# Adaptive layer-norm transformer with block-subset attention and mixture of experts

A Trainium2 kernel in raw Bass, and a series of changes to it. Each change is traced through the code, then its result is given.

The kernel embeds four sequences in a first batch loop, runs six layers of attention and feed-forward over each in a nested layer and batch loop, and ends with a final norm, a gate and expert layers. Five engine programs run side by side: sync issues most transfers, PE fills the two-slot PSUM `ring`, `acc` and `red`, ACT drains the ring in the layer loop and applies the functions, the vector engine handles maxima, norms and residuals, and Pool sums attention denominators and subset sums of the values. SBUF buffers such as `k_t`, `q_t` and the planes of `tmp` are reused for several purposes within one pass. Counting semaphores order the accesses, with most counts derived from `it`, `b`, the unit `u` or the half `t`. Each layer norm runs in two halves of 512 columns through `ln_mean`, `ln_centre`, `ln_square`, `ln_variance`, `ln_rstd`, `ln_norm` and `ln_affine`.

## The inputs

The reference program's inputs, by name, type and shape:

~~~text
L0_attn_x: float32 [4, 1024, 128]
L0_attn_Wq: float32 [6, 128, 128]
L0_attn_bq: float32 [6, 128]
L0_attn_Wk: float32 [6, 128, 128]
L0_attn_bk: float32 [6, 128]
L0_attn_Wv: float32 [6, 128, 128]
L0_attn_bv: float32 [6, 128]
L0_attn_Wo: float32 [6, 128, 128]
L0_attn_bo: float32 [6, 128]
L0_attn_W1: float32 [6, 128, 512]
L0_attn_b1: float32 [6, 512]
L0_attn_W2: float32 [6, 512, 128]
L0_attn_b2: float32 [6, 128]
L0_attn_ln1_g: float32 [6, 128]
L0_attn_ln1_b: float32 [6, 128]
L0_attn_ln2_g: float32 [6, 128]
L0_attn_ln2_b: float32 [6, 128]
L0_attn_lnf_g: float32 [128]
L0_attn_lnf_b: float32 [128]
L0_ffn_w_gate: float32 [16, 128]
L0_ffn_w1_e: float32 [16, 64, 128]
L0_ffn_w3_e: float32 [16, 64, 128]
L0_ffn_w2_e: float32 [16, 128, 64]
L0_ffn_w1_s: float32 [128, 128]
L0_ffn_w3_s: float32 [128, 128]
L0_ffn_w2_s: float32 [128, 128]
L0_c: float32 [4, 128]
L0_wmod: float32 [128, 768]
~~~

## The kernel

This version passes the check below. Parts that the changes do not touch are left out, as marked.

~~~python
from contextlib import ExitStack
import concourse.bass as bass
from concourse import mybir
F32 = mybir.dt.float32
ALU = mybir.AluOpType
ACT = mybir.ActivationFunctionType
AX_X = mybir.AxisListType.X
LAYERS, BATCH, SEQ, D, HEADS, HID = 6, 4, 1024, 128, 16, 512
HD = D // HEADS
LO = 8
BITS = 7
BLOCKS = SEQ // LO
HALF = SEQ // 2
ITERS = LAYERS * BATCH
FCH = HID // D
EPS = 1e-5
NEG = -1e30
SCALE = float(1.0 / (HD ** 0.5))
EXPERTS, GROUPS, EF = 16, 4, 64
MCH = 9
TILES = BATCH * SEQ // 128
def key_order():
    def by_size(j):
        return (bin(j).count("1"), j)
    return sorted(range(BLOCKS // 2), key=by_size), sorted(range(BLOCKS // 2, BLOCKS), key=by_size)
def placement():
    low, high = key_order()
    out, col = [], 0
    for js in (low, high):
        col = (col + HALF - 1) // HALF * HALF
        for j in js:
            n = LO << (BITS - bin(j).count("1"))
            out.append((j, col, n))
            col += n
    return out, col
PLACE, SCORE_COLS = placement()
UNIT = 2 * HALF
SUNITS = (SCORE_COLS + UNIT - 1) // UNIT
GAP = (sum(n for j, _, n in PLACE if j < BLOCKS // 2),
# ... lines 40 to 47 left out
    def runs(held):
        out = []
        for k in range(BITS - 1, -1, -1):
            kind = "fix" if (j >> k & 1 or k in held) else "free"
            val = held.get(k, 0)
            if out and out[-1][0] == kind and kind == "free":
                out[-1][1] += 1
            elif out and out[-1][0] == kind:
                out[-1] = [kind, out[-1][1] + 1, out[-1][2] * 2 + val]
            else:
                out.append([kind, 1, val])
        return out
    def strided(rs):
        free = [r for r in rs if r[0] == "free"]
        return len(free) - (1 if rs[-1][0] == "free" else 0)
# ... lines 63 to 80 left out
def view_queries(ap, rs):
    names, sizes, index = [], {}, [slice(None)]
    for q, (kind, bits, val) in enumerate(rs):
        names.append(f"r{q}")
        sizes[f"r{q}"] = 1 << bits
        index.append(slice(None) if kind == "free" else val)
    v = ap.rearrange("p (" + " ".join(names) + " l) -> p " + " ".join(names) + " l", l=LO, **sizes)
    return v[tuple(index) + (slice(None),)]
def view_block(ap, rs):
    free = [(f"r{q}", 1 << bits) for q, (kind, bits, _) in enumerate(rs) if kind == "free"]
    names = " ".join(n for n, _ in free)
    return ap.rearrange(f"p ({names} l) -> p {names} l", l=LO, **dict(free))
def adaln_kernel(nc, x_t, pe_t, wa, wb, lnf, c_t, wmod, w_gate, we1, we3, we2,
                 ident_c, ones_c, mean_c, neg_c, cnt_c, floor_c, tri_c, ind_c,
                 h_dram, v_dram, out):
    with ExitStack() as ctx:
        def sb(name, shape):
            return ctx.enter_context(nc.sbuf_tensor(name, shape, F32))
        def sem(name):
            return ctx.enter_context(nc.semaphore(name))
        ring = ctx.enter_context(nc.psum_tensor("ring", [128, 2, UNIT], F32))
        acc = ctx.enter_context(nc.psum_tensor("acc", [128, SEQ], F32))
        red = ctx.enter_context(nc.psum_tensor("red", [128, SEQ], F32))
        diag = sb("diag", [128, 3, 128, BLOCKS // 2])
        score = sb("score", [128, SCORE_COLS])
        h_in = sb("h_in", [128, SEQ])
        q_t = sb("q_t", [128, SEQ])
        k_t = sb("k_t", [128, SEQ])
        tmp = sb("tmp", [128, 4, SEQ])
        n_t = tmp[:, 0, :]
        n_rev = tmp[:, 1, :]
# ... lines 112 to 114 left out
        h_sq = tmp[:, 0, :]
        wa_s = sb("wa_s", [128, 3 * D + 3])
        wb_s = sb("wb_s", [128, D + 2 * HID + 6 + FCH])
        ident = sb("ident", [128, 128])
        ones_b = sb("ones_b", [128, 128])
        mean_w = sb("mean_w", [128, 128])
        neg = sb("neg", [128, LO])
        cnt = sb("cnt", [128, SEQ])
        floor = sb("floor", [128, 1])
        m_tok = sb("m_tok", [128, BLOCKS])
        mod = sb("mod", [128, 6, BATCH])
        cur = sb("cur", [128, 6])
        lnf_s = sb("lnf_s", [128, 2])
        eps = sb("eps", [128, 1])
        one = sb("one", [128, 1])
        bq, bk, bv = (wa_s[:, 3 * D + i:3 * D + i + 1] for i in range(3))
        wo = wb_s[:, 0:D]
        w1 = wb_s[:, D:D + HID].rearrange("p (c n) -> p c n", c=FCH)
        w2 = wb_s[:, D + HID:D + 2 * HID].rearrange("p (c n) -> p c n", c=FCH)
        vec = D + 2 * HID
        bo, b2, g1, be1, g2, be2 = (wb_s[:, vec + i:vec + i + 1] for i in range(6))
        b1 = [wb_s[:, vec + 6 + c:vec + 7 + c] for c in range(FCH)]
        s_wmod = score[:, 0:6 * D].rearrange("p (m n) -> p m n", m=6)
        s_c = score[:, 6 * D:6 * D + BATCH]
        s_sig = score[:, 6 * D + BATCH:6 * D + 2 * BATCH]
        s_sgn = score[:, 6 * D + 2 * BATCH:6 * D + 4 * BATCH]
        s_pe_view = score[:, 2 * UNIT:3 * UNIT]
# ... lines 142 to 209 left out
        s_lstd = sem("ln_rstd_ready")
        s_lnorm = sem("ln_normed")
        s_lout = sem("ln_output_ready")
        s_gelu = sem("gelu_ready")
        s_w1 = sem("ffn_up_done")
        s_w2 = sem("ffn_down_ready")
        s_x2 = sem("residual_ready")
        s_x2st = sem("residual_copied")
        s_gate = sem("gate_product_ready")
        s_gexp = sem("gate_exp_ready")
        s_gv = sem("gate_vector_steps")
        s_ctp = sem("combine_transposed")
        s_ctc = sem("combine_copied")
        s_gu = sem("expert_up_ready")
        s_cb = sem("combine_spread")
        s_sg = sem("expert_silu_ready")
        s_act = sem("expert_hidden_ready")
        s_hvs = sem("expert_hidden_steps")
        s_eo = sem("expert_out_ready")
        s_od = sem("expert_out_copied")
        s_out = sem("out_stored")
        block = ctx.enter_context(nc.Block())
        MOD_STEPS, GATE_STEPS = 4, 1
        PRE_LN, ITER_LN = 2 * BATCH, 4
        K_U, Q_U, V_U = (0, 1), (2,), (3,)
        S_U = 4
        G_U = S_U + SUNITS
        RING = G_U + 4
        assert RING % 2 == 0 and UNIT == SEQ
        def unit_spans(u):
            out = []
            for _, col, n in in_unit(u):
                if out and out[-1][1] == col - u * UNIT:
                    out[-1][1] += n
                else:
                    out.append([col - u * UNIT, col - u * UNIT + n])
            return out
        def chain(engine, signal, start=0):
            done = [start]
            def step(ins):
                ins.then_inc(signal, 1)
                done[0] += 1
                engine.wait_ge(signal, done[0])
            step.count = done
            return step
        def units_of_half(half):
            return [p for p in PLACE if (p[0] >= BLOCKS // 2) == half]
        def in_unit(u):
            return [p for p in PLACE if u * UNIT <= p[1] < (u + 1) * UNIT]
        MAXP = [(u, col, off, n, rs) for u in range(SUNITS) for j, col, nj in in_unit(u)
                for off, n, rs in pieces(j, nj)]
        NMAX = len(MAXP)
        @block.sync
        def _(sp):
            for dst, src in ((ident, ident_c), (ones_b, ones_c), (mean_w, mean_c), (neg, neg_c), (cnt, cnt_c),
                             (floor, floor_c), (lnf_s, lnf)):
                sp.dma_start(dst[:], src).then_inc(s_const, 16)
            sp.dma_start(s_c, c_t).then_inc(s_modw, 16)
            sp.dma_start(s_wmod, wmod.rearrange("p (m n) -> p m n", m=6)).then_inc(s_modw, 16)
            sp.dma_start(s_pe_view, pe_t).then_inc(s_modw, 16)
            with sp.Fori(0, BATCH) as b:
                sp.wait_ge(s_pe, b * 2)
                sp.dma_start(h_in[:], x_t[bass.ds(b, 1)].rearrange("a p n -> p (a n)")).then_inc(s_x, 16)
                sp.wait_ge(s_pe, b * 2 + 2)
                sp.dma_start(h_dram[bass.ds(b, 1)].rearrange("a p n -> p (a n)"), q_t[:]).then_inc(s_hst, 16)
            sp.wait_ge(s_hst, 16 * BATCH)
            with sp.Fori(0, LAYERS) as l:
                with sp.Fori(0, BATCH) as b:
                    it = l * BATCH + b
                    sp.wait_ge(s_vst, it * 16)
                    sp.dma_start(wa_s[:], wa[bass.ds(l, 1)].rearrange("a p n -> p (a n)")).then_inc(s_wa, 16)
                    sp.wait_ge(s_hst, it * 16 + 16)
                    sp.wait_ge(s_lcen, it * ITER_LN + PRE_LN - 2)
                    sp.dma_start(h_in[:], h_dram[bass.ds(b, 1)].rearrange("a p n -> p (a n)")).then_inc(s_h, 16)
                    sp.wait_ge(s_lout, it * ITER_LN + PRE_LN)
                    sp.dma_start(wb_s[:], wb[bass.ds(l, 1)].rearrange("a p n -> p (a n)")).then_inc(s_wb, 16)
                    sp.wait_ge(s_zero, 3)
                    sp.wait_ge(s_pv, it)
                    sp.wait_ge(s_free, it * RING + K_U[1] + 1)
                    for h in range(HEADS):
                        p = slice(h * HD, (h + 1) * HD)
                        sp.dma_start(diag[p, 0:2, h * LO:(h + 1) * LO, :],
                                     k_t[p, :].rearrange("p (a l j) -> p a l j", a=2, l=LO)).then_inc(s_kx, 16)
                    sp.wait_ge(s_free, it * RING + V_U[0] + 1)
                    sp.dma_start(v_dram, n_t).then_inc(s_vst, 16)
                    sp.wait_ge(s_vst, it * 16 + 16)
                    for half, slot, s in ((0, 2, s_vx0), (1, 0, s_vx1)):
                        if half:
                            sp.wait_ge(s_sdone, it + 1)
                        for h in range(HEADS):
                            src = v_dram[h * HD:(h + 1) * HD, :].rearrange("d (l j) -> l d j", l=LO)
                            sp.dma_start(diag[h * LO:(h + 1) * LO, slot, h * HD:(h + 1) * HD, :],
                                         src[:, :, half * BLOCKS // 2:(half + 1) * BLOCKS // 2]).then_inc(s, 16)
            sp.wait_ge(s_hst, 16 * (BATCH + ITERS))
            for dst, src in ((e_w1, we1), (e_w3, we3), (e_w2, we2), (e_tri, tri_c), (e_ind, ind_c)):
                sp.dma_start(dst, src).then_inc(s_modw, 16)
            sp.dma_start(e_wg, w_gate).then_inc(s_modw, 16)
            with sp.Fori(0, BATCH) as b:
                sp.wait_ge(s_x2, b * 2)
                sp.dma_start(h_in[:], h_dram[bass.ds(b, 1)].rearrange("a p n -> p (a n)")).then_inc(s_h, 16)
                sp.dma_start(x2[:, bass.ds(b * SEQ, SEQ)], x_t[bass.ds(b, 1)].rearrange("a p n -> p (a n)"))\
                    .then_inc(s_x, 16)
            with sp.Fori(0, BATCH) as b:
                for t in range(2):
                    sp.wait_ge(s_od, b * 4 + 2 * t + 2)
                    sp.dma_start(out[bass.ds(b, 1), :, t * HALF:(t + 1) * HALF].rearrange("a p n -> p (a n)"),
                                 out_s[:, t, :]).then_inc(s_out, 16)
            sp.wait_ge(s_out, 16 * 2 * BATCH)
        @block.tensor
        def _(pe):
            mm = nc.tensor.matmul
            def ln_mean(n, src, t, written):
                cols = slice(t * HALF, (t + 1) * HALF)
                if written is not None:
                    pe.wait_ge(s_lin, written + 1)
                mm(acc[:, cols], mean_w[:], src[:, cols], start=True, stop=True).then_inc(s_lmean, 1)
            def ln_variance(n, t):
                cols = slice(t * HALF, (t + 1) * HALF)
                pe.wait_ge(s_lsq, n + 1)
                mm(red[:, cols], mean_w[:], h_sq[:, cols], start=True, stop=True).then_inc(s_lvar, 1)
            def layer_norm(n, src, written=None):
                for t in range(2):
                    ln_mean(n + t, src, t, None if written is None else written + t)
                for t in range(2):
                    ln_variance(n + t, t)
# ... lines 335 to 338 left out
            last.then_inc(s_modp, 1)
            pe.wait_ge(s_const, 16 * 7)
            pe.wait_ge(s_modv, 1)
            with pe.Fori(0, BATCH) as b:
                pe.wait_ge(s_x, b * 16 + 16)
                layer_norm(b * 2, h_in)
            with pe.Fori(0, LAYERS) as l:
                with pe.Fori(0, BATCH) as b:
                    it = l * BATCH + b
                    def take(u):
                        pe.wait_ge(s_free, it * RING + u - 1) if u else pe.wait_ge(s_free, it * RING)
                        return ring[:, u % 2, :]
                    pe.wait_ge(s_wa, it * 16 + 16)
# ... lines 352 to 362 left out
                    pe.wait_ge(s_kx, it * 256 + 256)
                    pe.wait_ge(s_free, it * RING + Q_U[0] + 1)
                    for u in range(SUNITS):
                        dst = take(S_U + u)
# ... lines 367 to 389 left out
                    for u in range(SUNITS):
                        pe.wait_ge(s_exp, it * SUNITS + u + 1)
                        for j, col, nj in in_unit(u):
# ... lines 393 to 396 left out
                            for top in (0, 1):
                                for off, n, rs in pieces(j, nj, fixed_top=top):
                                    last = mm(view_queries(acc[:], rs), vals,
                                              view_block(score[:, col + off:col + off + n], rs),
                                              start=(j == 0), stop=(j == BLOCKS - 1 or (j == BLOCKS // 2 - 1 and top == 1)),
                                              skip_group_check=True)
                    last.then_inc(s_pv, 1)
                    pe.wait_ge(s_den, it * NMAX + NMAX)
                    pe.wait_ge(s_shift, it * SUNITS + SUNITS)
                    for t in range(2):
# ... lines 407 to 415 left out
                    for t in range(2):
                        pe.wait_ge(s_lout, it * ITER_LN + PRE_LN + t + 1)
                        for p in range(2):
                            dst = take(G_U + 2 * t + p)
# ... lines 420 to 423 left out
                    for t in range(2):
                        pe.wait_ge(s_free, it * RING + G_U + 2 * t + 2)
                        for c in range(FCH):
                            last = mm(acc[:, t * HALF:(t + 1) * HALF], w2[:, c, :], gl[:, t, c, :],
# ... lines 428 to 435 left out
            pe.wait_ge(s_modw, 48 + 96)
            pe.wait_ge(s_lout, base + 4 * BATCH)
            for c in range(TILES):
                last = mm(acc[:, c * EXPERTS:(c + 1) * EXPERTS], hm[:, c * 128:(c + 1) * 128], e_wg,
# ... lines 440 to 451 left out
            with pe.Fori(0, BATCH) as b:
                for t in range(2):
                    for c in range(MCH + 1):
                        if c < MCH:
                            n = 2 * MCH * b + t * MCH + c
                            q = (t * MCH + c) % 2
                            rhs = hm[:, bass.ds(b * SEQ + t * HALF, HALF)]
                            pe.wait_ge(s_act, n - 1 if t or c else n)
                            mm(ring[:, q, 0:HALF], e_w1[:, c, :], rhs, start=True, stop=True)
                            mm(ring[:, q, HALF:UNIT], e_w3[:, c, :], rhs, start=True, stop=True).then_inc(s_gu, 1)
# ... lines 462 to 465 left out
                        if c >= 1:
                            n = 2 * MCH * b + t * MCH + c - 1
                            pe.wait_ge(s_act, n + 1)
                            if c == 1:
                                pe.wait_ge(s_od, b * 4)
                            last = mm(acc[:, t * HALF:(t + 1) * HALF], e_w2[:, c - 1, :],
                                      m_z[:, (t * MCH + c - 1) % 2, :], start=(c == 1), stop=(c == MCH))
                    last.then_inc(s_eo, 1)
        @block.scalar
        def _(act):
            A = nc.scalar.activation
            def ln_square(n, t):
                cols = slice(t * HALF, (t + 1) * HALF)
                act.wait_ge(s_lcen, n + 1)
                A(h_sq[:, cols], k_t[:, cols], ACT.Square).then_inc(s_lsq, 1)
            def ln_rstd(n, t):
                cols = slice(t * HALF, (t + 1) * HALF)
                act.wait_ge(s_lvar, n + 1)
                A(red[:, cols], red[:, cols], ACT.Ln, bias=eps[:]).then_inc(s_lln, 1)
                act.wait_ge(s_lln, n + 1)
                A(red[:, cols], red[:, cols], ACT.Exp, scale=-0.5).then_inc(s_lstd, 1)
            def ln_affine(n, t, dst, g, beta):
                cols = slice(t * HALF, (t + 1) * HALF)
                act.wait_ge(s_lnorm, n + 1)
                A(dst[:, cols] if not isinstance(dst, list) else dst[t], h_sq[:, cols], ACT.Identity,
                  scale=g, bias=beta).then_inc(s_lout, 1)
            def layer_norm(n, dst, g, beta):
                for t in range(2):
                    ln_square(n + t, t)
                for t in range(2):
                    ln_rstd(n + t, t)
                for t in range(2):
                    ln_affine(n + t, t, dst, g, beta)
            act.wait_ge(s_modw, 48)
            A(s_sgn[:, 0:BATCH], s_c, ACT.Exp, scale=-1.0).then_inc(s_silu_e, 1)
            act.wait_ge(s_modv, MOD_STEPS)
            act.wait_ge(s_eps, 2)
            act.wait_ge(s_const, 16 * 7)
            with act.Fori(0, BATCH) as b:
                act.wait_ge(s_lout, b * 2)
                A(cur[:], mod[:, :, bass.ds(b, 1)].rearrange("p m a -> p (m a)"), ACT.Copy).then_inc(s_cur, 1)
                act.wait_ge(s_cur, b + 1)
                act.wait_ge(s_pe, b * 2)
                act.wait_ge(s_hst, b * 16)
                layer_norm(b * 2, q_t, cur[:, 1:2], cur[:, 0:1])
            with act.Fori(0, LAYERS) as l:
                with act.Fori(0, BATCH) as b:
                    it = l * BATCH + b
                    act.wait_ge(s_wa, it * 16 + 16)
                    act.wait_ge(s_hst, it * 16 + 64)
                    for t in range(2):
                        act.wait_ge(s_full, it * RING + K_U[t] + 1)
                        A(k_t[:, t * HALF:(t + 1) * HALF].rearrange("p (l j) -> p j l", l=LO),
                          ring[:, K_U[t] % 2, 0:HALF].rearrange("p (j l) -> p j l", l=LO), ACT.Identity, bias=bk)\
                            .then_inc(s_free, 1)
                    act.wait_ge(s_full, it * RING + Q_U[0] + 1)
                    A(q_t[:], ring[:, Q_U[0] % 2, :], ACT.Identity, bias=bq).then_inc(s_free, 1)
                    act.wait_ge(s_full, it * RING + V_U[0] + 1)
                    A(n_t.rearrange("p (l j) -> p j l", l=LO),
                      ring[:, V_U[0] % 2, :].rearrange("p (j l) -> p j l", l=LO), ACT.Identity, bias=bv)\
                        .then_inc(s_free, 1)
                    for u in range(SUNITS):
                        act.wait_ge(s_full, it * RING + S_U + u + 1)
                        for a, z in unit_spans(u):
                            last = A(score[:, u * UNIT + a:u * UNIT + z], ring[:, (S_U + u) % 2, a:z], ACT.Copy,
                                     scale=SCALE)
                        last.then_inc(s_free, 1)
                    act.wait_ge(s_mb, it + 1)
                    A(e0, red[:], ACT.Exp, scale=-1.0).then_inc(s_e0, 1)
                    for u in range(SUNITS):
                        act.wait_ge(s_shift, it * SUNITS + u + 1)
                        for a, z in unit_spans(u):
                            last = A(score[:, u * UNIT + a:u * UNIT + z], score[:, u * UNIT + a:u * UNIT + z], ACT.Exp)
                        last.then_inc(s_exp, 1)
                    layer_norm(it * ITER_LN + PRE_LN, q_t, g1, be1)
                    act.wait_ge(s_lout, it * ITER_LN + PRE_LN + 2)
                    for t in range(2):
                        for p in range(2):
                            u = G_U + 2 * t + p
                            act.wait_ge(s_full, it * RING + u + 1)
                            for c in range(2):
                                last = A(gl[:, t, 2 * p + c, :], ring[:, u % 2, c * HALF:(c + 1) * HALF], ACT.Gelu,
                                         bias=b1[2 * p + c])
                            last.then_inc(s_free, 1)
                    layer_norm(it * ITER_LN + PRE_LN + 2, q_t, g2, be2)
                    act.wait_ge(s_lout, it * ITER_LN + PRE_LN + ITER_LN)
                    act.dma_start(h_dram[bass.ds(b, 1)].rearrange("a p n -> p (a n)"), q_t[:]).then_inc(s_hst, 16)
            base = PRE_LN + ITERS * ITER_LN
            with act.Fori(0, BATCH) as b:
                act.wait_ge(s_lout, base + b * 4)
                act.wait_ge(s_x2, b * 2)
                A(cur[:], mod[:, :, bass.ds(b, 1)].rearrange("p m a -> p (m a)"), ACT.Copy).then_inc(s_cur, 1)
                act.wait_ge(s_cur, BATCH + b + 1)
                layer_norm(base + b * 4, q_t, lnf_s[:, 0:1], lnf_s[:, 1:2])
                layer_norm(base + b * 4 + 2, [hm[:, bass.ds(b * SEQ + t * HALF, HALF)] for t in range(2)],
                           cur[:, 4:5], cur[:, 3:4])
            act.wait_ge(s_gate, 1)
# ... lines 563 to 566 left out
            with act.Fori(0, BATCH) as b:
                act.wait_ge(s_od, b * 4)
                A(cur[:], mod[:, :, bass.ds(b, 1)].rearrange("p m a -> p (m a)"), ACT.Copy).then_inc(s_cur, 1)
                for t in range(2):
                    for c in range(MCH):
                        n = 2 * MCH * b + t * MCH + c
                        q = (t * MCH + c) % 2
                        act.wait_ge(s_gu, n + 1)
                        act.wait_ge(s_act, n - 1 if t or c else n)
                        A(m_sg[:, q, :], ring[:, q, 0:HALF], ACT.Silu).then_inc(s_sg, 1)
        @block.vector
        def _(dve):
            V = nc.vector
            def ln_centre(n, src, t):
                cols = slice(t * HALF, (t + 1) * HALF)
                dve.wait_ge(s_lmean, n + 1)
                V.tensor_tensor(k_t[:, cols], src[:, cols], acc[:, cols], ALU.subtract).then_inc(s_lcen, 1)
            def ln_norm(n, t):
                cols = slice(t * HALF, (t + 1) * HALF)
                dve.wait_ge(s_lstd, n + 1)
                V.tensor_tensor(h_sq[:, cols], red[:, cols], k_t[:, cols], ALU.mult).then_inc(s_lnorm, 1)
            def layer_norm(n, src):
                for t in range(2):
                    ln_centre(n + t, src, t)
                for t in range(2):
                    ln_norm(n + t, t)
            for a in range(3):
                V.memset(diag[:, a, :, :], 0.0).then_inc(s_zero, 1)
            V.memset(eps[:], EPS).then_inc(s_eps, 1)
            V.memset(one[:], 1.0).then_inc(s_eps, 1)
            mv = chain(dve, s_dv)
            dve.wait_ge(s_silu_e, 1)
            mv(V.tensor_scalar(s_sgn[:, 0:BATCH], s_sgn[:, 0:BATCH], 1.0, None, ALU.add))
            mv(V.reciprocal(s_sgn[:, 0:BATCH], s_sgn[:, 0:BATCH]))
            V.tensor_tensor(s_sig, s_c, s_sgn[:, 0:BATCH], ALU.mult).then_inc(s_silu, 1)
            dve.wait_ge(s_modp, 1)
            V.tensor_copy(mod[:], acc[:, 0:6 * BATCH].rearrange("p (m b) -> p m b", m=6)).then_inc(s_modv, 1)
            dve.wait_ge(s_modv, 1)
            dve.wait_ge(s_silu, 1)
            for m in (1, 4):
                V.tensor_scalar(mod[:, m, :], mod[:, m, :], 1.0, None, ALU.add).then_inc(s_modv, 1)
            for m in (2, 5):
                mv(V.tensor_scalar(s_sgn[:, 0:BATCH], mod[:, m, :], 0.0, 2.0, ALU.is_ge, ALU.mult))
                mv(V.tensor_scalar(s_sgn[:, BATCH:2 * BATCH], mod[:, m, :], -1.0, 0.25, ALU.mult, ALU.max))
                mv(V.tensor_tensor(s_sgn[:, BATCH:2 * BATCH], s_sgn[:, BATCH:2 * BATCH], mod[:, m, :], ALU.max))
                mv(V.tensor_scalar(s_sgn[:, 0:BATCH], s_sgn[:, 0:BATCH], -1.0, None, ALU.add))
                mv(V.tensor_tensor(mod[:, m, :], s_sgn[:, 0:BATCH], s_sgn[:, BATCH:2 * BATCH], ALU.mult)) \
                    if m == 2 else V.tensor_tensor(mod[:, m, :], s_sgn[:, 0:BATCH], s_sgn[:, BATCH:2 * BATCH],
                                                   ALU.mult).then_inc(s_modv, 1)
            assert MOD_STEPS == 4
            dve.wait_ge(s_modw, 48)
            with dve.Fori(0, BATCH) as b:
                dve.wait_ge(s_x, b * 16 + 16)
                layer_norm(b * 2, h_in)
                for t in range(2):
                    cols = slice(t * HALF, (t + 1) * HALF)
                    dve.wait_ge(s_lout, b * 2 + t + 1)
                    V.tensor_tensor(q_t[:, cols], q_t[:, cols], s_pe_view[:, cols], ALU.add).then_inc(s_pe, 1)
            with dve.Fori(0, LAYERS) as l:
                with dve.Fori(0, BATCH) as b:
                    it = l * BATCH + b
                    base = it * (NMAX + 1)
                    for k, (u, col, off, n, rs) in enumerate(MAXP):
                        if k == 0 or MAXP[k - 1][0] != u:
                            dve.wait_ge(s_free, it * RING + S_U + u + 1)
                        if k:
                            dve.wait_ge(s_max, base + k)
                        s = view_block(score[:, col + off:col + off + n], rs)
                        r = view_queries(red[:], rs)
                        if k == 0:
                            V.tensor_copy(r, s).then_inc(s_max, 1)
                        else:
                            V.tensor_tensor(r, r, s, ALU.max).then_inc(s_max, 1)
                    dve.wait_ge(s_max, base + NMAX)
                    neg_b = neg[:].unsqueeze(1).broadcast_to([128, BLOCKS, LO])
                    V.tensor_tensor(den.rearrange("p (i l) -> p i l", l=LO),
# ... lines 643 to 668 left out
                    V.reciprocal(den, den).then_inc(s_fin, 1)
                    dve.wait_ge(s_pv, it + 1)
                    V.tensor_tensor(acc[:], acc[:], n_t, ALU.add).then_inc(s_fin, 1)
                    dve.wait_ge(s_fin, f + 3)
                    V.tensor_tensor(q_t[:], acc[:], den, ALU.mult).then_inc(s_fin, 1)
                    for t in range(2):
                        cols = slice(t * HALF, (t + 1) * HALF)
                        dve.wait_ge(s_op, it * 2 + t + 1)
                        dve.wait_ge(s_kx, it * 256 + 256)
                        V.scalar_tensor_tensor(out=k_t[:, cols], in0=red[:, cols], scalar=bo, in1=h_in[:, cols],
                                               op0=ALU.add, op1=ALU.add).then_inc(s_lin, 1)
                    layer_norm(it * ITER_LN + PRE_LN, k_t)
                    for t in range(2):
                        cols = slice(t * HALF, (t + 1) * HALF)
                        dve.wait_ge(s_w2, it * 2 + t + 1)
                        V.scalar_tensor_tensor(out=k_t[:, cols], in0=acc[:, cols], scalar=b2, in1=q_t[:, cols],
                                               op0=ALU.add, op1=ALU.add).then_inc(s_lin, 1)
                    layer_norm(it * ITER_LN + PRE_LN + 2, k_t)
            base = PRE_LN + ITERS * ITER_LN
            with dve.Fori(0, BATCH) as b:
                dve.wait_ge(s_h, (ITERS + 1) * 16 + b * 16)
                dve.wait_ge(s_lnorm, base + b * 4)
                layer_norm(base + b * 4, h_in)
                dve.wait_ge(s_x, (BATCH + 1) * 16 + b * 16)
                dve.wait_ge(s_cur, BATCH + b + 1)
                for t in range(2):
                    cols = slice(t * HALF, (t + 1) * HALF)
                    dve.wait_ge(s_lout, base + b * 4 + t + 1)
                    V.scalar_tensor_tensor(out=k_t[:, cols], in0=q_t[:, cols], scalar=cur[:, 2:3],
                                           in1=x2[:, bass.ds(b * SEQ + t * HALF, HALF)], op0=ALU.mult,
                                           op1=ALU.add).then_inc(s_x2, 1)
                    dve.wait_ge(s_x2, b * 2 + t + 1)
                    V.tensor_scalar(x2[:, bass.ds(b * SEQ + t * HALF, HALF)], k_t[:, cols], 1.0, None, ALU.mult)\
                        .then_inc(s_lin, 1)
                layer_norm(base + b * 4 + 2, k_t)
            g = chain(dve, s_dv, start=mv.count[0])
            dve.wait_ge(s_gexp, 1)
# ... lines 706 to 748 left out
            with dve.Fori(0, BATCH) as b:
                dve.wait_ge(s_cur, 2 * BATCH + b + 1)
                for t in range(2):
                    for c in range(MCH):
# ... lines 753 to 755 left out
                        if c < MCH - 1:
                            V.tensor_tensor(m_y[:, q, :], m_sg[:, q, :], ring[:, q, HALF:UNIT], ALU.mult)\
                                .then_inc(s_hvs, 1)
                            steps = 2 * (MCH - 1) * b + t * (MCH - 1) + c + 1
                            dve.wait_ge(s_hvs, steps)
                            dve.wait_ge(s_cb, steps)
                            V.tensor_tensor(m_z[:, q, :], m_y[:, q, :], red[:, q * HALF:(q + 1) * HALF], ALU.mult)\
                                .then_inc(s_act, 1)
                        else:
                            V.tensor_tensor(m_z[:, q, :], m_sg[:, q, :], ring[:, q, HALF:UNIT], ALU.mult)\
                                .then_inc(s_act, 1)
                    cols = slice(t * HALF, (t + 1) * HALF)
                    dve.wait_ge(s_eo, b * 2 + t + 1)
                    dve.wait_ge(s_out, b * 32)
                    V.tensor_scalar(out_s[:, t, :], acc[:, cols], cur[:, 5:6], None, ALU.mult).then_inc(s_od, 1)
                    dve.wait_ge(s_od, b * 4 + 2 * t + 1)
                    V.tensor_tensor(out_s[:, t, :], out_s[:, t, :], x2[:, bass.ds(b * SEQ + t * HALF, HALF)],
                                    ALU.add).then_inc(s_od, 1)
        @block.gpsimd
        def _(pool):
            P = nc.gpsimd
            pool.wait_ge(s_eps, 2)
            pool.wait_ge(s_const, 16 * 7)
            with pool.Fori(0, LAYERS) as l:
                with pool.Fori(0, BATCH) as b:
                    it = l * BATCH + b
                    zb = it * 11
                    pool.wait_ge(s_vst, it * 16 + 16)
                    for k in range(10):
                        v = n_t.rearrange("p (a s w) -> p a s w", s=2, w=1 << k)
                        if k:
                            pool.wait_ge(s_z, zb + k)
                        P.tensor_tensor(v[:, :, 1, :], v[:, :, 1, :], v[:, :, 0, :], ALU.add).then_inc(s_z, 1)
                    pool.wait_ge(s_z, zb + 10)
                    P.tensor_tensor(n_rev.rearrange("p (j l) -> p j l", l=LO),
                                    n_t[:, SEQ - 1:SEQ].unsqueeze(2).broadcast_to([128, BLOCKS, LO]),
                                    n_t.rearrange("p (l j) -> p j l", l=LO)[:, ::-1, ::-1], ALU.subtract)\
                        .then_inc(s_z, 1)
                    base = it * NMAX
                    pool.wait_ge(s_mb, it + 1)
                    for k, (u, col, off, n, rs) in enumerate(MAXP):
                        if k == 0 or MAXP[k - 1][0] != u:
                            pool.wait_ge(s_exp, it * SUNITS + u + 1)
                        if k:
                            pool.wait_ge(s_den, base + k)
                        s = view_block(score[:, col + off:col + off + n], rs)
                        r = view_queries(den, rs)
                        if k == 0:
                            P.tensor_tensor(r, s, one[:].broadcast_to([128, n]), ALU.mult).then_inc(s_den, 1)
                        else:
                            P.tensor_tensor(r, r, s, ALU.add).then_inc(s_den, 1)
                        if k == 0:
                            pool.wait_ge(s_z, zb + 11)
                            pool.wait_ge(s_e0, it + 1)
                            P.tensor_tensor(n_t, n_rev, e0, ALU.mult).then_inc(s_ec, 1)
                            pool.wait_ge(s_ec, it * 2 + 1)
                            P.tensor_tensor(e0, e0, cnt[:], ALU.mult).then_inc(s_ec, 1)
def _constants():
    import numpy as np
    pos = np.arange(SEQ)
    level = np.frexp((pos + 1).astype(np.float64))[1] - 1
# ... lines 817 to 842 left out
def kernel(**inputs):
# ... lines 844 to 872 left out
    for name, v in arrays.items():
        feed[f"in_{name}"] = np.ascontiguousarray(v)
        args.append(nc.dram_tensor(f"in_{name}", v.shape, F32, kind="ExternalInput").ap())
    h_dram = nc.dram_tensor("h_scratch", (BATCH, D, SEQ), F32, kind="Internal").ap()
    v_dram = nc.dram_tensor("v_scratch", (D, SEQ), F32, kind="Internal").ap()
    out = nc.dram_tensor("out_t", (BATCH, D, SEQ), F32, kind="ExternalOutput").ap()
# ... lines 879 to 882 left out
~~~

## The check

Each version is built for the chip and then run in the instruction-level simulator with its race detector on. The run must end, and the outputs must be finite and agree with the reference within bounds. A version can fail by a data race (a PSUM bank conflict among them), a semaphore race, a deadlock, NaN or inf, wrong values, a read of memory that it has not written, or a refusal by the build. The simulator fills memory that was never written with NaN and refuses most reads of bytes that still belong to an earlier tile.

## Change 1, to the kernel above

~~~diff
--- before.py
+++ after.py
@@ -126,7 +126,6 @@
         cur = sb("cur", [128, 6])
         lnf_s = sb("lnf_s", [128, 2])
         eps = sb("eps", [128, 1])
-        one = sb("one", [128, 1])
         bq, bk, bv = (wa_s[:, 3 * D + i:3 * D + i + 1] for i in range(3))
         wo = wb_s[:, 0:D]
         w1 = wb_s[:, D:D + HID].rearrange("p (c n) -> p c n", c=FCH)
@@ -269,19 +268,24 @@
             sp.dma_start(s_pe_view, pe_t).then_inc(s_modw, 16)
             with sp.Fori(0, BATCH) as b:
                 sp.wait_ge(s_pe, b * 2)
+                sp.wait_ge(s_const, 16 * 7)
                 sp.dma_start(h_in[:], x_t[bass.ds(b, 1)].rearrange("a p n -> p (a n)")).then_inc(s_x, 16)
                 sp.wait_ge(s_pe, b * 2 + 2)
+                sp.wait_ge(s_const, 16 * 7)
                 sp.dma_start(h_dram[bass.ds(b, 1)].rearrange("a p n -> p (a n)"), q_t[:]).then_inc(s_hst, 16)
-            sp.wait_ge(s_hst, 16 * BATCH)
+                sp.wait_ge(s_hst, b * 16 + 16)
             with sp.Fori(0, LAYERS) as l:
                 with sp.Fori(0, BATCH) as b:
                     it = l * BATCH + b
                     sp.wait_ge(s_vst, it * 16)
+                    sp.wait_ge(s_const, 16 * 7)
                     sp.dma_start(wa_s[:], wa[bass.ds(l, 1)].rearrange("a p n -> p (a n)")).then_inc(s_wa, 16)
+                    sp.wait_ge(s_lcen, it * ITER_LN + PRE_LN - 2)
                     sp.wait_ge(s_hst, it * 16 + 16)
-                    sp.wait_ge(s_lcen, it * ITER_LN + PRE_LN - 2)
+                    sp.wait_ge(s_const, 16 * 7)
                     sp.dma_start(h_in[:], h_dram[bass.ds(b, 1)].rearrange("a p n -> p (a n)")).then_inc(s_h, 16)
                     sp.wait_ge(s_lout, it * ITER_LN + PRE_LN)
+                    sp.wait_ge(s_const, 16 * 7)
                     sp.dma_start(wb_s[:], wb[bass.ds(l, 1)].rearrange("a p n -> p (a n)")).then_inc(s_wb, 16)
                     sp.wait_ge(s_zero, 3)
                     sp.wait_ge(s_pv, it)
@@ -306,12 +310,15 @@
             sp.dma_start(e_wg, w_gate).then_inc(s_modw, 16)
             with sp.Fori(0, BATCH) as b:
                 sp.wait_ge(s_x2, b * 2)
+                sp.wait_ge(s_const, 16 * 7)
                 sp.dma_start(h_in[:], h_dram[bass.ds(b, 1)].rearrange("a p n -> p (a n)")).then_inc(s_h, 16)
+                sp.wait_ge(s_const, 16 * 7)
                 sp.dma_start(x2[:, bass.ds(b * SEQ, SEQ)], x_t[bass.ds(b, 1)].rearrange("a p n -> p (a n)"))\
                     .then_inc(s_x, 16)
             with sp.Fori(0, BATCH) as b:
                 for t in range(2):
                     sp.wait_ge(s_od, b * 4 + 2 * t + 2)
+                    sp.wait_ge(s_const, 16 * 7)
                     sp.dma_start(out[bass.ds(b, 1), :, t * HALF:(t + 1) * HALF].rearrange("a p n -> p (a n)"),
                                  out_s[:, t, :]).then_inc(s_out, 16)
             sp.wait_ge(s_out, 16 * 2 * BATCH)
@@ -499,7 +506,7 @@
             act.wait_ge(s_modw, 48)
             A(s_sgn[:, 0:BATCH], s_c, ACT.Exp, scale=-1.0).then_inc(s_silu_e, 1)
             act.wait_ge(s_modv, MOD_STEPS)
-            act.wait_ge(s_eps, 2)
+            act.wait_ge(s_eps, 1)
             act.wait_ge(s_const, 16 * 7)
             with act.Fori(0, BATCH) as b:
                 act.wait_ge(s_lout, b * 2)
@@ -538,7 +545,6 @@
                             last = A(score[:, u * UNIT + a:u * UNIT + z], score[:, u * UNIT + a:u * UNIT + z], ACT.Exp)
                         last.then_inc(s_exp, 1)
                     layer_norm(it * ITER_LN + PRE_LN, q_t, g1, be1)
-                    act.wait_ge(s_lout, it * ITER_LN + PRE_LN + 2)
                     for t in range(2):
                         for p in range(2):
                             u = G_U + 2 * t + p
@@ -593,7 +599,6 @@
             for a in range(3):
                 V.memset(diag[:, a, :, :], 0.0).then_inc(s_zero, 1)
             V.memset(eps[:], EPS).then_inc(s_eps, 1)
-            V.memset(one[:], 1.0).then_inc(s_eps, 1)
             mv = chain(dve, s_dv)
             dve.wait_ge(s_silu_e, 1)
             mv(V.tensor_scalar(s_sgn[:, 0:BATCH], s_sgn[:, 0:BATCH], 1.0, None, ALU.add))
@@ -687,7 +692,6 @@
             base = PRE_LN + ITERS * ITER_LN
             with dve.Fori(0, BATCH) as b:
                 dve.wait_ge(s_h, (ITERS + 1) * 16 + b * 16)
-                dve.wait_ge(s_lnorm, base + b * 4)
                 layer_norm(base + b * 4, h_in)
                 dve.wait_ge(s_x, (BATCH + 1) * 16 + b * 16)
                 dve.wait_ge(s_cur, BATCH + b + 1)
@@ -774,8 +778,6 @@
         @block.gpsimd
         def _(pool):
             P = nc.gpsimd
-            pool.wait_ge(s_eps, 2)
-            pool.wait_ge(s_const, 16 * 7)
             with pool.Fori(0, LAYERS) as l:
                 with pool.Fori(0, BATCH) as b:
                     it = l * BATCH + b
@@ -801,7 +803,7 @@
                         s = view_block(score[:, col + off:col + off + n], rs)
                         r = view_queries(den, rs)
                         if k == 0:
-                            P.tensor_tensor(r, s, one[:].broadcast_to([128, n]), ALU.mult).then_inc(s_den, 1)
+                            P.tensor_copy(r, s).then_inc(s_den, 1)
                         else:
                             P.tensor_tensor(r, r, s, ALU.add).then_inc(s_den, 1)
                         if k == 0:
~~~

The change removes `one` and its memset, makes Pool's first `den` step a copy, drops Pool's two opening waits and the `s_lout` and `s_lnorm` waits, and adds, moves and reorders sync waits. Two things are to be checked: whether Gelu writes `gl` only after `ln_affine` has read any bytes they share, and whether `ln_centre` overwrites `k_t` only after the preceding `ln_norm` has read it.

`gl[:, t, 2 * p + c, :]` spans 2 × 4 × 512 = 4096 words a partition. The printed `sb(...)` buffers, `score` at 17608 columns included, take about 52,480 of the 53,248 words that the Trainium skill's SBUF page leaves usable, so `gl` is an overlay. Its definition is left out, but it has exactly the size of `tmp`, whose plane 0 is `h_sq`. If it lies there, `gl[:, 0, 1, :]` is the second half of `h_sq`, which `ln_affine` reads at t = 1. In the first layer pass PE's wait on `s_lout` before unit `G_U` asks for 9, the t = 0 step. The deleted ACT wait asked for 10. That Gelu write is therefore unordered against the t = 1 read.

A chip's strict FIFO places a whole 512-column Gelu between the two; the detector still requires a completed semaphore.

`ln_centre` in the final-norm loop keeps `s_h` and `s_lmean`. At b = 1 neither counts pass 0's second `ln_norm` reads of `k_t`, which `s_lnorm` at 108 reported. That second race lies after 24 layer passes, so the Gelu race is met first.

Verdict: it fails with a data race.

Result: the version failed with a data race.

~~~text
RaceCondition: Single-core race (core 0)
WRITE(tmp) without proper synchronization with prior op READ(tmp) which is Activation instruction #88, but this WRITE is only synchronized with Activation instructions through #87.
Prior Instruction I-1449 : ACT Activation wait:S[ln_normed]>=R[Activation_tmp_1434] out=[dt.float32@q_t_set+512:[[1024, 128], [1, 512]]] in=[dt.float32@tmp_set+512:[[4096, 128], [1, 512]], dt.float32@wb_s_set+1155:[[1162, 128], [1, 1]], dt.float32@wb_s_set+1154:[[1162, 128], [1, 1]], 0] func=ActivationFunctionType.Identity  update:S[ln_output_ready]++1
Current Instruction I-1454 : ACT Activation out=[dt.float32@tmp_set+512:[[4096, 128], [1, 512]]] in=[dt.float32@ring_set+512:[[2048, 128], [1, 512]], dt.float32@wb_s_set+1159:[[1162, 128], [1, 1]], 1, 0] func=ActivationFunctionType.Gelu  update:S[ring_unit_drained]++1
~~~

## Change 2, to the kernel above

~~~diff
--- before.py
+++ after.py
@@ -687,7 +687,6 @@
             base = PRE_LN + ITERS * ITER_LN
             with dve.Fori(0, BATCH) as b:
                 dve.wait_ge(s_h, (ITERS + 1) * 16 + b * 16)
-                dve.wait_ge(s_lnorm, base + b * 4)
                 layer_norm(base + b * 4, h_in)
                 dve.wait_ge(s_x, (BATCH + 1) * 16 + b * 16)
                 dve.wait_ge(s_cur, BATCH + b + 1)
~~~

The change removes the vector engine's wait on `s_lnorm` at the head of each pass of the final-norm batch loop, before `layer_norm(base + b * 4, h_in)`. Two things are to be checked: whether the preceding `ln_norm` reads of `k_t` are ordered before `ln_centre` overwrites it, and whether the scalar engine's preceding `ln_square` reads of `k_t` are ordered before that same write.

`ln_norm` reads `k_t` and signals through `s_lnorm`; `base` is 8 + 24 × 4 = 104. At b = 0 the `s_h` wait covers the last layer's reads, because that load follows `sp.wait_ge(s_hst, 16 * (BATCH + ITERS))`, and each ACT store follows `s_lout`, which follows `s_lnorm`. At b = 1 the removed line asked for 108, every `ln_norm` of pass 0. What stays is `s_h`, whose load needs `s_x2` at 2, a count raised before pass 0's second `layer_norm`, and `s_lmean`, raised by `ln_mean` over the loaded `h_in`. So `ln_centre` at t = 0 rewrites 512 columns of `k_t` with no count reporting that `ln_norm` has finished reading them.

`ln_square` raises `s_lsq`, which `ln_variance` awaits; `s_lvar` and `s_lstd` follow. The last `ln_norm` of pass 0 waits for `s_lstd` at 108, so the scalar reads are ordered.

The t = 1 `ln_norm` stands between read and write, and the Trainium skill's VectorE page finds one intervening op enough even for a read after a write. By that measurement a chip is likely unharmed; the detector's rule is broken.

Verdict: it fails with a data race.

Result: the version failed with a data race.

~~~text
RaceCondition: Single-core race (core 0)
WRITE(k_t) without proper synchronization with prior op READ(k_t) which is DVE instruction #7184, but this WRITE is only synchronized with DVE instructions through #7183.
Prior Instruction I-2652 : DVE TensorTensor wait:S[ln_rstd_ready]>=R[DVE_tmp_2643] out=[dt.float32@tmp_set:[[4096, 128], [1, 512]]] in=[dt.float32@red_set:[[1024, 128], [1, 512]], dt.float32@k_t_set:[[1024, 128], [1, 512]]] op=AluOpType.mult  update:S[ln_normed]++1
Current Instruction I-2600 : DVE TensorTensor wait:S[ln_mean_ready]>=R[DVE_tmp_2597] out=[dt.float32@k_t_set:[[1024, 128], [1, 512]]] in=[dt.float32@h_in_set:[[1024, 128], [1, 512]], dt.float32@acc_set:[[1024, 128], [1, 512]]] op=AluOpType.subtract  update:S[ln_centred]++1
~~~

## Change 3, to the kernel above

~~~diff
--- before.py
+++ after.py
@@ -774,8 +774,6 @@
         @block.gpsimd
         def _(pool):
             P = nc.gpsimd
-            pool.wait_ge(s_eps, 2)
-            pool.wait_ge(s_const, 16 * 7)
             with pool.Fori(0, LAYERS) as l:
                 with pool.Fori(0, BATCH) as b:
                     it = l * BATCH + b
@@ -801,7 +799,7 @@
                         s = view_block(score[:, col + off:col + off + n], rs)
                         r = view_queries(den, rs)
                         if k == 0:
-                            P.tensor_tensor(r, s, one[:].broadcast_to([128, n]), ALU.mult).then_inc(s_den, 1)
+                            P.tensor_copy(r, s).then_inc(s_den, 1)
                         else:
                             P.tensor_tensor(r, r, s, ALU.add).then_inc(s_den, 1)
                         if k == 0:
~~~

The change removes Pool's opening waits on `s_eps` and `s_const` and replaces its first `den` step, a multiply by `one`, with a `tensor_copy`. Two things are to be checked: whether Pool's read of `cnt` is ordered after the load of `cnt` by the waits that remain, and whether `P.tensor_copy(r, s)` writes the same elements of `den` with the same values as the multiply.

Pool reads `cnt` in `P.tensor_tensor(e0, e0, cnt[:], ALU.mult)`, behind `pool.wait_ge(s_e0, it + 1)`. That count comes from ACT's `A(e0, red[:], ACT.Exp, scale=-1.0)`, which ACT issues after its own `act.wait_ge(s_const, 16 * 7)`. Seven constant loads, `cnt` among them, add 16 each, so 112 is reached only when all seven have landed. `s_e0` at 1 therefore already implies a loaded `cnt`. `s_eps` stood for the memsets of `eps` and `one`. Pool now reads neither, and both memsets remain, so ACT's `act.wait_ge(s_eps, 2)` is still met.

The copy takes `s = view_block(score[:, col + off:col + off + n], rs)` into `r = view_queries(den, rs)`, the very operands of the multiply. `one` held 1.0, and a product with 1.0 is the source value, so `den` receives the same numbers in the same places. The copy stays behind the `s_mb` and `s_exp` waits and adds one to `s_den`. Step k = 1 finds `base + 1`, and PE's wait for `it * NMAX + NMAX` is reached.

Verdict: it passes the check.

Result: the version passed the check.

## Change 4, to the kernel above

~~~diff
--- before.py
+++ after.py
@@ -228,6 +228,8 @@
         s_eo = sem("expert_out_ready")
         s_od = sem("expert_out_copied")
         s_out = sem("out_stored")
+        ONE = 1
+        STARTED = (s_vst, s_lout, s_pv, s_pe, s_hst, s_free, s_x2, s_act, s_od, s_out)
         block = ctx.enter_context(nc.Block())
         MOD_STEPS, GATE_STEPS = 4, 1
         PRE_LN, ITER_LN = 2 * BATCH, 4
@@ -261,6 +263,8 @@
         NMAX = len(MAXP)
         @block.sync
         def _(sp):
+            for s in STARTED:
+                sp.sem_inc(s, ONE)
             for dst, src in ((ident, ident_c), (ones_b, ones_c), (mean_w, mean_c), (neg, neg_c), (cnt, cnt_c),
                              (floor, floor_c), (lnf_s, lnf)):
                 sp.dma_start(dst[:], src).then_inc(s_const, 16)
@@ -268,11 +272,11 @@
             sp.dma_start(s_wmod, wmod.rearrange("p (m n) -> p m n", m=6)).then_inc(s_modw, 16)
             sp.dma_start(s_pe_view, pe_t).then_inc(s_modw, 16)
             with sp.Fori(0, BATCH) as b:
-                sp.wait_ge(s_pe, b * 2)
+                sp.wait_ge(s_pe, ONE + b * 2)
                 sp.dma_start(h_in[:], x_t[bass.ds(b, 1)].rearrange("a p n -> p (a n)")).then_inc(s_x, 16)
-                sp.wait_ge(s_pe, b * 2 + 2)
+                sp.wait_ge(s_pe, ONE + b * 2 + 2)
                 sp.dma_start(h_dram[bass.ds(b, 1)].rearrange("a p n -> p (a n)"), q_t[:]).then_inc(s_hst, 16)
-            sp.wait_ge(s_hst, 16 * BATCH)
+            sp.wait_ge(s_hst, ONE + 16 * BATCH)
             with sp.Fori(0, LAYERS) as l:
                 with sp.Fori(0, BATCH) as b:
                     it = l * BATCH + b
~~~

The change has sync add `ONE` to the ten semaphores of `STARTED` at its start and raises by `ONE` the thresholds of three sync waits, on `s_pe` and `s_hst`. Two things are to be checked: whether every wait on a `STARTED` semaphore with an unchanged threshold still implies the work it stands for, and whether the raised thresholds match the counts that `s_pe` and `s_hst` reach.

`ln_affine` raises `s_lout` once per half, and its count now starts at 1. In the first batch loop the position add is guarded by `dve.wait_ge(s_lout, b * 2 + t + 1)`. At b = 0, t = 0 the threshold is 1, which `sp.sem_inc(s, ONE)` supplies alone. The vector engine has by then passed `s_lstd` at 2 for its `ln_norm` steps, so it follows ACT's two `ln_rstd` steps. `ln_affine`, which writes `q_t`, comes after `s_lnorm` on ACT, and nothing now holds the add behind it. The add may read `q_t[:, cols]` before the other engine has written it; a chip could read wrong data too.

`s_pe` gains two per batch and `s_hst` 16 per store, so `ONE + b * 2`, `ONE + b * 2 + 2` and `ONE + 16 * BATCH` match exactly. Other thresholds stay one short: `sp.wait_ge(s_free, it * RING + K_U[1] + 1)` asks for 2 and is met with one of two `k_t` halves drained. That fault lies in the layer loop, after the first batch loop has already gone wrong.

Verdict: it fails with a data race.

Result: the version failed with a data race.

~~~text
RaceCondition: Single-core race (core 0)
READ(q_t) without proper synchronization with prior op WRITE(q_t) which is Activation instruction #9, but this READ is only synchronized with Activation instructions through #8.
Prior Instruction I-1230 : ACT Activation wait:S[ln_normed]>=R[Activation_tmp_1213] out=[dt.float32@q_t_set:[[1024, 128], [1, 512]]] in=[dt.float32@tmp_set:[[4096, 128], [1, 512]], dt.float32@cur_set:[[6, 128], [1, 1]], dt.float32@cur_set+1:[[6, 128], [1, 1]], 0] func=ActivationFunctionType.Identity  update:S[ln_output_ready]++1
Current Instruction I-1752 : DVE TensorTensor wait:S[ln_output_ready]>=R[DVE_tmp_1739] out=[dt.float32@q_t_set:[[1024, 128], [1, 512]]] in=[dt.float32@q_t_set:[[1024, 128], [1, 512]], dt.float32@score_set+2048:[[17608, 128], [1, 512]]] op=AluOpType.add  update:S[pos_added]++1
~~~

## Change 5, on top of change 3

~~~diff
--- before.py
+++ after.py
@@ -126,7 +126,6 @@
         cur = sb("cur", [128, 6])
         lnf_s = sb("lnf_s", [128, 2])
         eps = sb("eps", [128, 1])
-        one = sb("one", [128, 1])
         bq, bk, bv = (wa_s[:, 3 * D + i:3 * D + i + 1] for i in range(3))
         wo = wb_s[:, 0:D]
         w1 = wb_s[:, D:D + HID].rearrange("p (c n) -> p c n", c=FCH)
@@ -261,6 +260,8 @@
         NMAX = len(MAXP)
         @block.sync
         def _(sp):
+            def settle():
+                sp.wait_ge(s_const, 16 * 7)
             for dst, src in ((ident, ident_c), (ones_b, ones_c), (mean_w, mean_c), (neg, neg_c), (cnt, cnt_c),
                              (floor, floor_c), (lnf_s, lnf)):
                 sp.dma_start(dst[:], src).then_inc(s_const, 16)
@@ -269,33 +270,45 @@
             sp.dma_start(s_pe_view, pe_t).then_inc(s_modw, 16)
             with sp.Fori(0, BATCH) as b:
                 sp.wait_ge(s_pe, b * 2)
+                settle()
                 sp.dma_start(h_in[:], x_t[bass.ds(b, 1)].rearrange("a p n -> p (a n)")).then_inc(s_x, 16)
                 sp.wait_ge(s_pe, b * 2 + 2)
+                settle()
                 sp.dma_start(h_dram[bass.ds(b, 1)].rearrange("a p n -> p (a n)"), q_t[:]).then_inc(s_hst, 16)
-            sp.wait_ge(s_hst, 16 * BATCH)
+                sp.wait_ge(s_hst, b * 16 + 16)
+                settle()
             with sp.Fori(0, LAYERS) as l:
                 with sp.Fori(0, BATCH) as b:
                     it = l * BATCH + b
                     sp.wait_ge(s_vst, it * 16)
+                    settle()
                     sp.dma_start(wa_s[:], wa[bass.ds(l, 1)].rearrange("a p n -> p (a n)")).then_inc(s_wa, 16)
+                    sp.wait_ge(s_lcen, it * ITER_LN + PRE_LN - 2)
+                    settle()
                     sp.wait_ge(s_hst, it * 16 + 16)
-                    sp.wait_ge(s_lcen, it * ITER_LN + PRE_LN - 2)
+                    settle()
                     sp.dma_start(h_in[:], h_dram[bass.ds(b, 1)].rearrange("a p n -> p (a n)")).then_inc(s_h, 16)
                     sp.wait_ge(s_lout, it * ITER_LN + PRE_LN)
+                    settle()
                     sp.dma_start(wb_s[:], wb[bass.ds(l, 1)].rearrange("a p n -> p (a n)")).then_inc(s_wb, 16)
                     sp.wait_ge(s_zero, 3)
                     sp.wait_ge(s_pv, it)
+                    settle()
                     sp.wait_ge(s_free, it * RING + K_U[1] + 1)
+                    settle()
                     for h in range(HEADS):
                         p = slice(h * HD, (h + 1) * HD)
                         sp.dma_start(diag[p, 0:2, h * LO:(h + 1) * LO, :],
                                      k_t[p, :].rearrange("p (a l j) -> p a l j", a=2, l=LO)).then_inc(s_kx, 16)
                     sp.wait_ge(s_free, it * RING + V_U[0] + 1)
+                    settle()
                     sp.dma_start(v_dram, n_t).then_inc(s_vst, 16)
                     sp.wait_ge(s_vst, it * 16 + 16)
+                    settle()
                     for half, slot, s in ((0, 2, s_vx0), (1, 0, s_vx1)):
                         if half:
                             sp.wait_ge(s_sdone, it + 1)
+                            settle()
                         for h in range(HEADS):
                             src = v_dram[h * HD:(h + 1) * HD, :].rearrange("d (l j) -> l d j", l=LO)
                             sp.dma_start(diag[h * LO:(h + 1) * LO, slot, h * HD:(h + 1) * HD, :],
@@ -306,12 +319,14 @@
             sp.dma_start(e_wg, w_gate).then_inc(s_modw, 16)
             with sp.Fori(0, BATCH) as b:
                 sp.wait_ge(s_x2, b * 2)
+                settle()
                 sp.dma_start(h_in[:], h_dram[bass.ds(b, 1)].rearrange("a p n -> p (a n)")).then_inc(s_h, 16)
                 sp.dma_start(x2[:, bass.ds(b * SEQ, SEQ)], x_t[bass.ds(b, 1)].rearrange("a p n -> p (a n)"))\
                     .then_inc(s_x, 16)
             with sp.Fori(0, BATCH) as b:
                 for t in range(2):
                     sp.wait_ge(s_od, b * 4 + 2 * t + 2)
+                    settle()
                     sp.dma_start(out[bass.ds(b, 1), :, t * HALF:(t + 1) * HALF].rearrange("a p n -> p (a n)"),
                                  out_s[:, t, :]).then_inc(s_out, 16)
             sp.wait_ge(s_out, 16 * 2 * BATCH)
@@ -499,7 +514,7 @@
             act.wait_ge(s_modw, 48)
             A(s_sgn[:, 0:BATCH], s_c, ACT.Exp, scale=-1.0).then_inc(s_silu_e, 1)
             act.wait_ge(s_modv, MOD_STEPS)
-            act.wait_ge(s_eps, 2)
+            act.wait_ge(s_eps, 1)
             act.wait_ge(s_const, 16 * 7)
             with act.Fori(0, BATCH) as b:
                 act.wait_ge(s_lout, b * 2)
@@ -538,7 +553,6 @@
                             last = A(score[:, u * UNIT + a:u * UNIT + z], score[:, u * UNIT + a:u * UNIT + z], ACT.Exp)
                         last.then_inc(s_exp, 1)
                     layer_norm(it * ITER_LN + PRE_LN, q_t, g1, be1)
-                    act.wait_ge(s_lout, it * ITER_LN + PRE_LN + 2)
                     for t in range(2):
                         for p in range(2):
                             u = G_U + 2 * t + p
@@ -593,7 +607,6 @@
             for a in range(3):
                 V.memset(diag[:, a, :, :], 0.0).then_inc(s_zero, 1)
             V.memset(eps[:], EPS).then_inc(s_eps, 1)
-            V.memset(one[:], 1.0).then_inc(s_eps, 1)
             mv = chain(dve, s_dv)
             dve.wait_ge(s_silu_e, 1)
             mv(V.tensor_scalar(s_sgn[:, 0:BATCH], s_sgn[:, 0:BATCH], 1.0, None, ALU.add))
@@ -687,7 +700,6 @@
             base = PRE_LN + ITERS * ITER_LN
             with dve.Fori(0, BATCH) as b:
                 dve.wait_ge(s_h, (ITERS + 1) * 16 + b * 16)
-                dve.wait_ge(s_lnorm, base + b * 4)
                 layer_norm(base + b * 4, h_in)
                 dve.wait_ge(s_x, (BATCH + 1) * 16 + b * 16)
                 dve.wait_ge(s_cur, BATCH + b + 1)
@@ -799,6 +811,7 @@
                         s = view_block(score[:, col + off:col + off + n], rs)
                         r = view_queries(den, rs)
                         if k == 0:
+                            pool.wait_ge(s_zero, 3)
                             P.tensor_copy(r, s).then_inc(s_den, 1)
                         else:
                             P.tensor_tensor(r, r, s, ALU.add).then_inc(s_den, 1)
~~~

The change removes `one`, adds `settle()` waits on `s_const` in sync, moves and reorders sync waits, adds a Pool wait on `s_zero`, and drops the `s_lout` and `s_lnorm` waits. Two things are to be checked: whether `ln_centre` overwrites `k_t` only after the preceding `ln_norm` has read it, and whether Gelu writes `gl` only after `ln_affine` has read any bytes they share.

In the final-norm loop `layer_norm(base + b * 4, h_in)` opens with `ln_centre` writing `k_t`, last read by the previous pass's second `ln_norm`, which signals `s_lnorm`. With `base` = 104, the dropped wait asked for 108 at b = 1. `s_h` remains, behind `s_x2` at 2, a count raised before that `ln_norm`; `s_lmean` follows the `h_in` load, and `settle()` adds only `s_const`. The read is unordered, but it lies after 24 layer passes.

`gl` is indexed over 2 × 4 × 512 = 4096 words. The printed buffers leave under 1000 of the 53,248 usable words, so it is an overlay; its definition is left out, but `tmp` is exactly that size. If it lies there, `gl[:, 0, 1, :]` is words 512 to 1023 of plane 0, the half of `h_sq` that `ln_affine` reads at t = 1. In layer pass 0 PE starts unit `G_U` at `s_lout` 9, the t = 0 step; ACT's dropped wait asked for 10. Gelu writes that half with the t = 1 read unreported, and this race is met first. A chip's FIFO puts a full Gelu between them, but the detector still requires a completed semaphore.

Verdict: it fails with a data race.

Result: the version failed with a data race.

~~~text
RaceCondition: Single-core race (core 0)
WRITE(tmp) without proper synchronization with prior op READ(tmp) which is Activation instruction #88, but this WRITE is only synchronized with Activation instructions through #87.
Prior Instruction I-1455 : ACT Activation wait:S[ln_normed]>=R[Activation_tmp_1440] out=[dt.float32@q_t_set+512:[[1024, 128], [1, 512]]] in=[dt.float32@tmp_set+512:[[4096, 128], [1, 512]], dt.float32@wb_s_set+1155:[[1162, 128], [1, 1]], dt.float32@wb_s_set+1154:[[1162, 128], [1, 1]], 0] func=ActivationFunctionType.Identity  update:S[ln_output_ready]++1
Current Instruction I-1460 : ACT Activation out=[dt.float32@tmp_set+512:[[4096, 128], [1, 512]]] in=[dt.float32@ring_set+512:[[2048, 128], [1, 512]], dt.float32@wb_s_set+1159:[[1162, 128], [1, 1]], 1, 0] func=ActivationFunctionType.Gelu  update:S[ring_unit_drained]++1
~~~

## Change 6, to the kernel above

~~~diff
--- before.py
+++ after.py
@@ -269,19 +269,24 @@
             sp.dma_start(s_pe_view, pe_t).then_inc(s_modw, 16)
             with sp.Fori(0, BATCH) as b:
                 sp.wait_ge(s_pe, b * 2)
+                sp.wait_ge(s_const, 16 * 7)
                 sp.dma_start(h_in[:], x_t[bass.ds(b, 1)].rearrange("a p n -> p (a n)")).then_inc(s_x, 16)
                 sp.wait_ge(s_pe, b * 2 + 2)
+                sp.wait_ge(s_const, 16 * 7)
                 sp.dma_start(h_dram[bass.ds(b, 1)].rearrange("a p n -> p (a n)"), q_t[:]).then_inc(s_hst, 16)
-            sp.wait_ge(s_hst, 16 * BATCH)
+                sp.wait_ge(s_hst, b * 16 + 16)
             with sp.Fori(0, LAYERS) as l:
                 with sp.Fori(0, BATCH) as b:
                     it = l * BATCH + b
                     sp.wait_ge(s_vst, it * 16)
+                    sp.wait_ge(s_const, 16 * 7)
                     sp.dma_start(wa_s[:], wa[bass.ds(l, 1)].rearrange("a p n -> p (a n)")).then_inc(s_wa, 16)
+                    sp.wait_ge(s_lcen, it * ITER_LN + PRE_LN - 2)
                     sp.wait_ge(s_hst, it * 16 + 16)
-                    sp.wait_ge(s_lcen, it * ITER_LN + PRE_LN - 2)
+                    sp.wait_ge(s_const, 16 * 7)
                     sp.dma_start(h_in[:], h_dram[bass.ds(b, 1)].rearrange("a p n -> p (a n)")).then_inc(s_h, 16)
                     sp.wait_ge(s_lout, it * ITER_LN + PRE_LN)
+                    sp.wait_ge(s_const, 16 * 7)
                     sp.dma_start(wb_s[:], wb[bass.ds(l, 1)].rearrange("a p n -> p (a n)")).then_inc(s_wb, 16)
                     sp.wait_ge(s_zero, 3)
                     sp.wait_ge(s_pv, it)
~~~

The change adds sync waits on `s_const` before five transfers, moves the `s_hst` wait into the first batch loop with a per-pass threshold, and swaps the `s_hst` and `s_lcen` waits. Two things are to be checked: whether each added or moved wait is reached by increments already issued, and whether each `h_in` load still follows the `h_dram` store it needs and the last reads of `h_in`.

`s_const` is raised by seven loads at the head of sync, 16 each, all issued before the first batch loop, so each added wait for 112 is met by transfers already issued. The moved wait asks for `b * 16 + 16` directly after store b, which brings `s_hst` to that value; at b = 3 it is 64, all four stores. Between the two swapped waits sync issues nothing, and both counts come from earlier passes.

For it < 4 that 64 covers the row to be loaded. For it ≥ 4 ACT stored the row in pass it − 4, store number it + 1 on `s_hst`, which `it * 16 + 16` names; `act.wait_ge(s_hst, it * 16 + 64)` keeps successive stores apart. In a layer pass `in1=h_in[:, cols]` feeds the `k_t` that the first layer norm centres, and `s_lcen` at it × 4 + 6 counts both its halves in pass it − 1. At it = 0, sync has passed `s_pe` at 8, which follows every `ln_centre` of the first batch loop. Each load keeps its order.

Verdict: it passes the check.

Result: the version passed the check.
